# A change to a kernel

A Trainium2 kernel in raw Bass. Each change is traced through the code before it is run; then its result is given, and at the end why.

## The inputs

From the reference program:

~~~python
kernel_name = 'mk_flamingo_gated_d1_seqx_r8_a998d9'
~~~

The reference program's inputs, by name, type and shape:

~~~text
x: float32 [4, 256, 256]
ctx_1024: float32 [4, 256, 128]
g_xattn: float32 [1]
g_ffn: float32 [1]
L0_xattn_in_proj_w: float32 [256, 128]
L0_xattn_conv_w: float32 [256, 4]
L0_xattn_conv_b: float32 [256]
L0_xattn_x_proj_w: float32 [40, 256]
L0_xattn_dt_proj_w: float32 [256, 8]
L0_xattn_dt_proj_b: float32 [256]
L0_xattn_A_log: float32 [256, 16]
L0_xattn_D: float32 [256]
L0_ffn_gate_w: float32 [256, 8]
L0_ffn_w0: float32 [8, 256, 512]
L0_ffn_w1: float32 [8, 256, 512]
L0_ffn_wo: float32 [8, 512, 256]
L0_ffn_decoder_segment_ids: int32 [4, 256]
L0_ffn_decoder_positions: int32 [4, 256]
~~~

## The kernel

This version passes the check below. Parts that the changes do not touch are left out, as marked.

~~~python
from contextlib import ExitStack
import numpy as np
import concourse.bass as bass
from concourse import mybir
F32 = mybir.dt.float32
F32R = mybir.dt.float32r
I32 = mybir.dt.int32
U32 = mybir.dt.uint32
ALU = mybir.AluOpType
ACT = mybir.ActivationFunctionType
AX_X = mybir.AxisListType.X
P = 128
B, L, DX = 4, 256, 256
DM, DI, DS, DC, DR = 128, 256, 16, 4, 8
E, MH, TOPK = 8, 512, 2
TOK = B * L
NBLK = TOK // P
NQ = 2
QB = B // NQ
QT = QB * L
QBLK = QT // P
NT = NQ * DS * 2
SLOTS = (TOK * TOPK - E) // P + E
# ... lines 24 to 26 left out
TURN_X_AT, X_OUT_AT, BASE_AT, BASE_OUT_AT = (24, 36), (29, 41), (30, 42), (35, 47)
ADD_X_AT, ADD_GZ_AT, X2_OUT_AT = (48, 49), (50, 51), (55, 56)
ADD_NEXT_AT = 59
ROUTER_AT, LOGITS_AT, STATS_AT = 57, 60, (56, 57, 59)
RAW_AT, LOW_AT, ROOT_AT = 4, 3, 62
UNROLL = 6
WARM = 1
# ... lines 34 to 43 stand in the diff
C_RING = 4
def build(nc, x, ctx_1024, g_xattn, g_ffn, in_proj_w, conv_w, conv_b, x_proj_w, dt_proj_w, dt_proj_b,
          A_log, D, gate_w, w0, w1, wo, out):
    stack = ExitStack()
    with stack:
        def sb(name, shape, dt=F32):
            return stack.enter_context(nc.sbuf_tensor(name, shape, dt))
        def sem(name):
            return stack.enter_context(nc.semaphore(name))
        at_W = -(-nc.sbuf_base // 32) * 32
# ... lines 54 to 85 left out
        at_states = nc.sbuf_base
# ... lines 87 to 96 left out
        ident = sb("ident", [P, P])
        ones = sb("ones", [P, P])
        scaled_id = sb("scaled_id", [P, P])
        before = sb("before", [P, P])
# ... lines 101 to 113 left out
        rstd = sb("rstd", [P, 2, NBLK])
        nmr = sb("nmr", [P, NBLK])
        gate_sb = sb("gate_sb", [P, 2, E])
        lg = sb("lg", [P, QT])
        xproj_sb = lg[0:DR + 2 * DS, 0:DX]
        diag_D = lg[:, DX:2 * DX].rearrange("p (h e) -> p h e", h=2)
        ended = lg[:, 0:SLOTS * E].rearrange("p (s e) -> p s e", e=E)
        gc, gc_gz = sb("gc", [P, 2, E]), sb("gc_gz", [P, 2, E])
        base = sb("base", [P, NBLK, E])
        logits = sb("logits", [P, NBLK, E])
        top = sb("top", [P, NBLK, 8])
        topi = sb("topi", [P, NBLK, 8], U32)
        iota_e = sb("iota_e", [P, QBLK, E])
# ... lines 127 to 132 stand in the diff
        carry = sb("carry", [P, E, NBLK])
        upto = sb("upto", [P, E, NBLK])
# ... lines 135 to 140 stand in the diff
        iota_c = sb("iota_c", [P, 1, COLS])
        slot_f = sb("slot_f", [P, SLOTS])
# ... lines 143 to 153 stand in the diff
        gap = sb("gap", [P, NBLK])
        egap = sb("egap", [P, NBLK])
        eden = sb("eden", [P, NBLK])
        wts = sb("wts", [P, NQ, TOPK, QBLK])
        w_at = sb("w_at", [P, COLS])
        sp_exp = [dA[:, h, :] for h in range(2)] + [tapwT[:, h, :, :].rearrange("p k e -> p (k e)") for h in range(2)]
        delta, du = ([t[:, q, h, :] for q in range(NQ) for h in range(2)] for t in (delta_sb, du_sb))
        hid = dA
        def overlay(name, shape, offset):
            return nc.alloc_sbuf_tensor_at(name, shape, F32R, offset=offset)
        x_tile = [hC[:, 0, i * DX:(i + 1) * DX] for i in range(2)]
        row_hot = overlay("row_hot", [P, NQ * TOPK * QBLK, P], at_states)
# ... lines 166 to 177 stand in the diff
        dt_w = xT[:, 0, :].rearrange("p (h e) -> p h e", h=2)
        PD = [stack.enter_context(nc.psum_tensor(f"PD{i}", [P, 512], F32)) for i in range(2)]
        PU = [stack.enter_context(nc.psum_tensor(f"PU{i}", [P, 512], F32)) for i in range(2)]
        PY = stack.enter_context(nc.psum_tensor("PY", [P, 2, QT], F32))
        PZ = [stack.enter_context(nc.psum_tensor(f"PZ{i}", [P, 512], F32)) for i in range(2)]
        bank = [PD[0][:, :], PD[1][:, :], PU[0][:, :], PU[1][:, :], PY[:, 0, :], PY[:, 1, :], PZ[0][:, :], PZ[1][:, :]]
        xprojT_ps = [bank[3][:, h * 64:h * 64 + DR + 2 * DS] for h in range(2)]
        dtwT_ps = [bank[3][0:DR, (h + 1) * P:(h + 2) * P] for h in range(2)]
        gate_sum = bank[3][:, 3 * P + 8:3 * P + 8 + E]
        dt_w_ps = bank[6]
        inwT_ps = bank[0][:, 0:2 * P]
        XI = {(0, 0): bank[0], (1, 0): bank[2], (1, 1): bank[5]}
        CONV = bank[1]
        DRAW = [bank[i] for i in (6, 7, 6, 7)]
# ... lines 192 to 199 stand in the diff
        tapw_ok, ctxT_ps, ctxT_ok, ctxT_act, tapT_ps, tapT_ok = map(sem, ("tapw_ok", "ctxT_ps", "ctxT_ok", "ctxT_act", "tapT_ps", "tapT_ok"))
        smallT_ps, small_ok, Aexp_ok, Aneg_ok, sel_ok = map(sem, ("smallT_ps", "small_ok", "Aexp_ok", "Aneg_ok", "sel_ok"))
        tanh_ok, stats_ok, ln_var, rstd_ok, nmr_ok, zs_ok = map(sem, ("tanh_ok", "stats_ok", "ln_var", "rstd_ok", "nmr_ok", "zs_ok"))
        inwT_ps_ok, inwT_ok, xi_ps = map(sem, ("inwT_ps_ok", "inwT_ok", "xi_ps"))
        taps_ok = {(q, h): sem(f"taps_ok{q}{h}") for q, h in ((0, 0), (1, 0), (1, 1))}
        conv_ps, u_ok, xd_ps, dt_ok, bc_hi, bc_lo, draw_ps, abs_ok, relu_ok, sp_exp_ok, sp_ln_ok, one_plus, rest_ok = map(
            sem, ("conv_ps", "u_ok", "xd_ps", "dt_ok", "bc_hi", "bc_lo", "draw_ps", "abs_ok", "relu_ok", "sp_exp_ok", "sp_ln_ok",
                  "one_plus", "rest_ok"))
        delta_ok, du_ok = sem("delta_ok"), sem("du_ok")
        delta_ps, delta_copied, du_pool = map(sem, ("delta_ps", "delta_copied", "du_pool"))
# ... lines 210 to 216 stand in the diff
            sem, ("x2_ok", "stats2_ok", "ln_var2", "rstd2_ok", "nmr2_ok", "xn_ok", "logit_ps"))
        gc_ok, xT_turned, xT_kept, base_ps, base_kept = map(
            sem, ("gc_ok", "xT_turned", "xT_kept", "base_ps", "base_kept"))
# ... lines 220 to 226 stand in the diff
        dtwT_ok, dt_w_made, dt_w_ok, first_tap, base_ok = map(sem, ("dtwT_ok", "dt_w_made", "dt_w_ok", "first_tap", "base_ok"))
        base_pool, relu_act = sem("base_pool"), sem("relu_act")
        x_in = [sem("x_in0"), sem("x_in1")]
        xT_ps, xT_ok, g_ps, u_ps, silu_ok, hid_ok, hidT_ps, hidT_ok, hidT_split, WO_ok, WO_split, y_ps, y_sb = map(
            sem, ("xT_ps", "xT_ok", "g_ps", "u_ps", "silu_ok", "hid_ok", "hidT_ps", "hidT_ok", "hidT_split", "WO_ok", "WO_split",
                  "y_ps", "y_sb"))
        y_out = [sem("y_out0"), sem("y_out1")]
        slot_hot_ok, wts_ok, slot_w_ok, w_at_ps, w_at_ok = map(sem, ("slot_hot_ok", "wts_ok", "slot_w_ok", "w_at_ps", "w_at_ok"))
        stored = sem("stored")
        block = stack.enter_context(nc.Block())
        def whole_part(i):
            w, e, k = SPLITS[i]
# ... lines 239 to 246 left out
        def _(sp):
# ... lines 248 to 254 left out
            for i, gv in enumerate((g_xattn, g_ffn)):
                sp.dma_start(gates[:, i:i + 1], gv.rearrange("(a n) -> a n", a=1).to_broadcast((P, 1))).then_inc(ld["gates"], 16)
# ... lines 257 to 276 left out
            sp.wait_ge(hc_done, NT - 1)
            sp.wait_ge(exp_done, NT)
            sp.wait_ge(dbu_done, NT)
            load_WO(0)
            load_WO(1)
            sp.wait_ge(last_hc, 1)
# ... lines 283 to 291 left out
        def _(pool):
            pool.memset(ident[:, :], 0.0).then_inc(consts, 1)
# ... lines 294 to 298 left out
            pool.tensor_tensor(sel[:, :], ident[:, BC_HI:BC_HI + 2 * DS], ident[:, BC_LO:BC_LO + 2 * DS], ALU.add).then_inc(sel_ok, 1)
            pool.memset(ones[:, :], 1.0).then_inc(consts, 1)
# ... lines 301 to 323 left out
            for h in range(2):
                pool.tensor_scalar(diag_D[:, h, :], ident[:, :], cols[:, 2, h:h + 1], None, ALU.mult).then_inc(diag_ok, 1)
# ... lines 326 to 328 left out
            def drive_input(c):
                pool.wait_ge(delta_copied, c - 1)
                pool.wait_ge(u_ok, 2 * NQ)
                pool.tensor_tensor(du[c], delta[c], u[:, c // 2, c % 2, :], ALU.mult).then_inc(du_pool, 1)
            def lower(i):
                pool.wait_ge(W_hi_ok, i + 1)
                pool.tensor_tensor(lo_part(i), whole_part(i), hi_part(i), ALU.subtract).then_inc(W_lo_pool, 1)
            def times_C(at, end):
                for n in range(at, end):
# ... lines 338 to 342 left out
                    pool.tensor_tensor(hC[:, n % 2, :], states[:, n % RING, :], C_rep[:, pair % C_RING, :], ALU.mult).then_inc(hc_done, 1)
                    if n in SPLIT_AT:
                        lower(SPLIT_AT.index(n))
            times_C(0, DU_AT[0])
            drive_input(2)
# ... lines 348 to 357 stand in the diff
            def x_gather(s):
                if s >= 2:
                    pool.wait_ge(xT_ps, s - 1)
                pool.indirect_dma_start(out=x_tile[s % 2], out_offset=None, in_=x_rows,
                                        in_offset=bass.IndirectOffsetOnAxis(ap=x_at[:, s:s + 1], axis=0)).then_inc(x_in[s % 2], 16)
            for s in range(4):
                x_gather(s)
            pool.wait_ge(stored, 16 * NQ)
            for s in range(SLOTS):
                if s + 4 < SLOTS:
                    x_gather(s + 4)
                if s:
                    pool.wait_ge(y_out[1 - s % 2], 16 * ((s + 1) // 2))
                pool.wait_ge(y_sb, s + 1)
                pool.indirect_dma_start(out=out, out_offset=bass.IndirectOffsetOnAxis(ap=y_at[:, s:s + 1], axis=0),
                                        in_=y_tile[s % 2], in_offset=None, compute_op=ALU.add).then_inc(y_out[s % 2], 16)
        @block.scalar
        def _(act):
# ... lines 376 to 378 left out
            for v, vec in enumerate((conv_b, dt_proj_b, D)):
# ... lines 380 to 385 left out
            act.activation(ctxT[:, QB:, DC - 1:].rearrange("p b (l r) -> p b r l", r=2),
                           bank[5].rearrange("p (b r l) -> p b r l", b=QB, r=2), ACT.Copy).then_inc(ctxT_act, 1)
            act.wait_ge(tapT_ps, 1)
            act.activation(tapwT[:, 1, :, :].rearrange("p k e -> p (k e)"), bank[7], ACT.Copy).then_inc(tapT_ok, 1)
# ... lines 390 to 393 left out
            def root_first(q):
# ... lines 395 to 398 left out
                act.activation(rstd[:, 0, cut], std[:, 0, cut], ACT.Exp, scale=-0.5).then_inc(rstd_ok, 1)
            start_taps(0, 0)
            act.wait_ge(smallT_ps, 1)
            act.activation(dtwT[:, :, :].rearrange("r h e -> r (h e)"), bank[3][0:DR, P:3 * P], ACT.Copy).then_inc(dtwT_ok, 1)
# ... lines 403 to 411 left out
            def normed(blocks):
                act.wait_ge(nmr2_ok, blocks[-1] // QBLK + 1)
                for i in blocks:
                    act.activation(xn[:, i, :], xs[:, i, :], ACT.Identity, bias=nmr[:, i:i + 1],
                                   scale=rstd[:, 1, i:i + 1]).then_inc(xn_ok, 1)
# ... lines 417 to 431 left out
            def upper(i):
                act.activation(hi_part(i), whole_part(i), ACT.Copy).then_inc(W_hi_ok, 1)
# ... lines 434 to 511 left out
            def root(q):
# ... lines 513 to 516 left out
                act.activation(rstd[:, 1, cut], std[:, 1, cut], ACT.Exp, scale=-0.5).then_inc(rstd2_ok, 1)
# ... lines 518 to 551 left out
            decay(16, NT)
            act.wait_ge(exp_done, NT)
            act.preload_act_table_set("silu_and_others")
            for i in (QBLK, QBLK + 2, QBLK + 1, QBLK + 3):
                silu_z(i)
            act.preload_act_table_set("natural_log_exp_and_others")
# ... lines 558 to 573 stand in the diff
            act.preload_act_table_set("silu_and_others")
            act.wait_ge(ld["wo"], 16 * E)
            act.wait_ge(x_stored, 16 * NQ)
            act.wait_ge(stored, 16 * NQ)
            def xT_out(s, i):
# ... lines 579 to 581 left out
                act.activation(xT_hi[i].rearrange("p k t -> p (k t)"), bank[6][:, i * DX:(i + 1) * DX], ACT.Copy).then_inc(xT_ok, 1)
            def silu(s, i):
# ... lines 584 to 586 left out
                act.activation(hid[:, i, :], bank[i][:, :], ACT.Silu).then_inc(silu_ok, 1)
            def hidT_out(s, i):
# ... lines 589 to 591 left out
                act.activation(hidT_hi[:, :, :].rearrange("p k t -> p (k t)"), bank[4 + i], ACT.Copy).then_inc(hidT_ok, 1)
            def WO_out(s, i):
                expert = act.value_load(slot_tab[0:1, bass.ds(s, 1)], min_val=0, max_val=E - 1)
                if not (isinstance(s, int) and s < 2):
                    act.wait_ge(y_ps, s - 1)
                for h in range(2):
                    cut = slice(2 * h, 2 * h + 2)
                    act.activation(WO_hi[i][:, cut, :].rearrange("p k n -> p (k n)"),
                                   WO[:, bass.ds(expert, 1), cut, :].rearrange("p o k n -> p (o k n)"), ACT.Copy).then_inc(WO_ok, 1)
# ... lines 601 to 615 left out
            act.wait_ge(slots_ok, 1)
# ... lines 617 to 632 left out
        def _(pe):
# ... lines 634 to 640 left out
            for h in range(2):
                mm = pe.transpose(inwT_ps[:, h * P:(h + 1) * P], inw[:, h, :], ident[:, :])
            mm.then_inc(inwT_ps_ok, 1)
            pe.wait_ge(tapw_ok, DC)
            for k in range(DC):
                mm = pe.transpose(bank[7][:, k * P:(k + 1) * P], tapw[:, 1, k, :], ident[:, :])
# ... lines 647 to 658 left out
            for h in range(2):
                mm = pe.transpose(xprojT_ps[h], xproj_sb[:, :].rearrange("k (e h) -> k h e", h=2)[:, h, :], ident[0:DR + 2 * DS, 0:DR + 2 * DS])
# ... lines 661 to 663 left out
            for h in range(2):
                mm = pe.matmul(dt_w_ps[:, h * DI:(h + 1) * DI], xproj_sb[0:DR, :].rearrange("k (e h) -> k h e", h=2)[:, h, :],
# ... lines 666 to 668 left out
            for k in range(DC):
                mm = pe.matmul(CONV.rearrange("p (b l) -> p b l", b=QB), tapwT[:, 1, k, :],
                               ctxT[:, 0:QB, k:k + L], start=(k == 0), stop=(k == DC - 1))
            mm.then_inc(conv_ps, 1)
            def x_dbl(q):
                for h in range(2):
                    mm = pe.matmul(XD[q], xprojT[:, h, :], u[:, q, h, :], start=(h == 0), stop=(h == 1))
                mm.then_inc(xd_ps, 1)
            def delta_raw(c):
                q, to = divmod(c, 2)
                for h in range(2):
                    pe.wait_ge(u_ok, 2 * q + h + 1)
                    mm = pe.matmul(DRAW[c], dt_w[:, h, to * P:(to + 1) * P], u[:, q, h, :], start=(h == 0), stop=(h == 1))
# ... lines 682 to 689 left out
            for k in range(2):
                mm = pe.matmul(gate_sum, ones[:, :], gate_sb[:, k, :], start=(k == 0), stop=(k == 1))
# ... lines 692 to 714 left out
            def through(at, end):
                for n in range(at, end):
                    ahead = n // 2 + 2
                    if ahead < NT // 2 and n % 2 == 0:
                        spread_C(ahead)
                    sum_states(n)
                    if ahead + 1 < NT // 2 and n % 2 == 0:
                        spread_B(ahead + 1)
            def delta_sum(c):
# ... lines 724 to 728 left out
                pe.matmul(DRAW[c], ident[:, :], sp_ln[c], start=False, stop=True).then_inc(delta_ps, 1)
            def turn_x(q):
# ... lines 731 to 734 left out
                for k in range(2):
                    for r in range(QBLK):
                        mm = pe.transpose(PZ[k][:, r * P:(r + 1) * P], x_cols[:, q * QBLK + r, k, :], ident[:, :])
                    mm.then_inc(xT_turned, 1)
            def base_logits(q):
                pe.wait_ge(xT_kept, 2 * q + 2)
                pe.wait_ge(gc_ok, 1)
                for r in range(QBLK):
                    for k in range(2):
                        mm = pe.matmul(PZ[0][:, r * E:(r + 1) * E], xT[:, k, r * P:(r + 1) * P], gc[:, k, :], start=(k == 0), stop=(k == 1))
                mm.then_inc(base_ps, 1)
            def add_x(q, r):
                if q:
                    pe.wait_ge(x2_ok, r + 1)
                    if r:
                        pe.wait_ge(logits_ok, 2)
                else:
                    pe.wait_ge(base_kept, NQ)
                for l in range(2):
                    pe.matmul(PZ[r][:, l * DX:(l + 1) * DX], ident[:, :], xs[:, q * QBLK + 2 * r + l, :], start=(l == 0), stop=False)
            def add_gz(q, r):
                pe.wait_ge(gz_ok, 2 * q + 2)
                x2 = PZ[r][:, :].rearrange("p (l e h) -> p l h e", l=2, h=2)
                for l in range(2):
                    for h in range(2):
                        mm = pe.matmul(x2[:, l, h, :], z_cols[:, q * QBLK + 2 * r + h, l, :], scaled_id[:, :], start=False, stop=(l == 1 and h == 1))
                mm.then_inc(x2_ps, 1)
            def router(q):
                pe.wait_ge(gc_ok, 3)
                for h in range(2):
# ... lines 765 to 767 left out
                    for r in range(QBLK):
                        at = h * 64 + r * E
                        mm = pe.matmul(LOGITS[q][h][:, at:at + E], z_cols[:, q * QBLK + 2 * (r // 2) + h, r % 2, :],
                                       gc_gz[:, h, :], start=True, stop=True)
                    mm.then_inc(logit_ps, 1)
            def ranks():
# ... lines 774 to 781 stand in the diff
            pe.wait_ge(gc_ok, 1)
            spread_C(0)
            pe.wait_ge(relu_ok, 1)
            pe.wait_ge(abs_ok, 1)
            delta_raw(2)
# ... lines 787 to 792 left out
            through(0, RAW_AT)
# ... lines 794 to 807 left out
            at = BASE_AT[1] + 1
            for r in range(QB):
                through(at, ADD_X_AT[r] + 1)
                add_x(0, r)
                at = ADD_X_AT[r] + 1
            for r in range(QB):
                through(at, ADD_GZ_AT[r] + 1)
                add_gz(0, r)
                at = ADD_GZ_AT[r] + 1
            through(at, ROUTER_AT + 1)
            router(0)
            at = ROUTER_AT + 1
# ... lines 820 to 836 stand in the diff
            pe.wait_ge(c_ok, NT // 2)
            ranks()
            pe.wait_ge(neg_ok, 2)
            pe.wait_ge(gz_ok, 2 * NQ)
            pe.wait_ge(logits_ok, 2 * NQ)
# ... lines 842 to 848 stand in the diff
                if j % 4 == 0:
# ... lines 850 to 860 stand in the diff
                if not (isinstance(s, int) and s < 1):
                    pe.wait_ge(xT_split, s)
                for k in range(2):
                    mm = pe.transpose(bank[6][:, i * DX + k * P:i * DX + (k + 1) * P], x_tile[i][:, k * P:(k + 1) * P], ident[:, :])
                mm.then_inc(xT_ps, 1)
            def product(hi, lo, dest, i, expert, done, split=None):
                terms = [(x, w, k) for x, w in ((xT_hi, hi), (xT_hi, lo), (xT_lo, hi)) for k in range(2)]
                for n, (x, w, k) in enumerate(terms):
                    if split is not None and n == 4:
                        pe.wait_ge(xT_split, split)
                    mm = pe.matmul(dest[i][:, :], x[i][:, k, :], w[:, bass.ds(expert, 1), k, :].rearrange("p o m -> p (o m)"),
                                   start=(n == 0), stop=(n == len(terms) - 1))
                mm.then_inc(done, 1)
# ... lines 874 to 882 left out
            def hid_turn(s, i):
# ... lines 884 to 888 left out
                for k in range(4):
                    mm = pe.transpose(bank[4 + i][:, k * P:(k + 1) * P], hid[:, i, k * P:(k + 1) * P], ident[:, :])
                mm.then_inc(hidT_ps, 1)
            def down(s, i):
# ... lines 893 to 896 left out
                for n, (x, w) in enumerate(((hidT_hi, WO_hi[i]), (hidT_hi, WO_lo[i]), (hidT_lo, WO_hi[i]))):
# ... lines 898 to 901 left out
                    for k in range(4):
                        mm = pe.matmul(bank[7][:, i * DX:(i + 1) * DX], x[:, k, :], w[:, k, :],
                                       start=(n == 0 and k == 0), stop=(n == 2 and k == 3))
                mm.then_inc(y_ps, 1)
            def expert_of(s):
                return pe.value_load(slot_tab[0:1, bass.ds(s, 1)], min_val=0, max_val=E - 1)
            def step(s, i, loaded, turn=True, nxt=True):
                if nxt:
                    follows = expert_of(s + 1)
                if turn:
                    x_turn(s + 2, i, loaded)
                hid_turn(s, i)
                if nxt:
                    gate(s + 1, 1 - i, follows)
                    up(s + 1, 1 - i, follows)
                down(s, i)
# ... lines 918 to 927 stand in the diff
            with pe.Fori(0, (SLOTS - 5) // UNROLL) as t:
                for j in range(UNROLL):
                    step(UNROLL * t + (2 + j), j % 2, 8 * UNROLL * t + (48 + 16 * (j // 2)))
            step(SLOTS - 3, 0, 16 * ((SLOTS + 1) // 2))
            last = expert_of(SLOTS - 1)
            hid_turn(SLOTS - 2, 1)
            gate(SLOTS - 1, 0, last)
            down(SLOTS - 2, 1)
            up(SLOTS - 1, 0, last)
            step(SLOTS - 1, 0, 0, turn=False, nxt=False)
        @block.vector
        def _(dve):
# ... lines 940 to 942 left out
            for k in range(DC):
                dve.tensor_scalar(tapw[:, 1, k, :], inw[:, 1, :], convw[:, 1, k:k + 1], None, ALU.mult).then_inc(tapw_ok, 1)
            dve.wait_ge(ctxT_ps, 2 * QB)
            dve.tensor_copy(ctxT[:, 0:QB, DC - 1:].rearrange("p b (l r) -> p b r l", r=2),
                            bank[4].rearrange("p (b r l) -> p b r l", b=QB, r=2)).then_inc(ctxT_ok, 1)
            dve.memset(xprojT[:, :, 0:BC_HI], 0.0).then_inc(small_ok, 1)
            def first_stats(q):
# ... lines 950 to 958 left out
                dve.tensor_scalar(vare[:, 0, cut], mv[:, 0, cut, 1], EPS, None, ALU.add).then_inc(stats_ok, 1)
            def first_mean(q):
                cut = slice(q * QBLK, (q + 1) * QBLK)
                dve.wait_ge(rstd_ok, q + 1)
                dve.scalar_tensor_tensor(out=nmr[:, cut], in0=mv[:, 0, cut, 0], scalar=-1.0, in1=rstd[:, 0, cut],
                                         op0=ALU.mult, op1=ALU.mult).then_inc(nmr_ok, 1)
            def taps(q, h):
# ... lines 966 to 968 left out
                for back in range(1, DC):
                    if back > 1:
                        dve.wait_ge(taps_ok[q, h], back - 1)
                    dve.scalar_tensor_tensor(out=q_u[:, :, back:], in0=xi[:, :, 0:L - back], scalar=convw[:, h, DC - 1 - back:DC - back],
                                             in1=q_u[:, :, back:], op0=ALU.mult, op1=ALU.add).then_inc(taps_ok[q, h], 1)
# ... lines 974 to 978 left out
            def centred_gate():
                dve.wait_ge(smallT_ps, 2)
                dve.wait_ge(small_ok, 3)
                dve.scalar_tensor_tensor(out=gc[:, :, :], in0=gate_sum.rearrange("p (o e) -> p o e", o=1).to_broadcast((P, 2, E)), scalar=-1.0 / DX,
                                         in1=gate_sb[:, :, :], op0=ALU.mult, op1=ALU.add).then_inc(gc_ok, 1)
# ... lines 984 to 1037 left out
            def through(at, end):
                for n in range(at, end):
                    if n + 1 < NT:
                        drive(n + 1)
                    scan(n)
# ... lines 1043 to 1056 left out
            def variance(q):
# ... lines 1058 to 1063 left out
                dve.tensor_scalar(vare[:, 1, cut], mv[:, 1, cut, 1], EPS, None, ALU.add).then_inc(stats2_ok, 1)
            def normed(q):
                cut = slice(q * QBLK, (q + 1) * QBLK)
                dve.wait_ge(rstd2_ok, q + 1)
                dve.scalar_tensor_tensor(out=nmr[:, cut], in0=mv[:, 1, cut, 0], scalar=-1.0, in1=rstd[:, 1, cut],
                                         op0=ALU.mult, op1=ALU.mult).then_inc(nmr2_ok, 1)
            steps = [0]
            def link(ins):
                ins.then_inc(route, 1)
                steps[0] += 1
                dve.wait_ge(route, steps[0])
            def mark(ins):
                ins.then_inc(route, 1)
                steps[0] += 1
                return steps[0]
            def need(step):
                dve.wait_ge(route, step)
            def logits_of(q):
                cut = slice(q * QBLK, (q + 1) * QBLK)
                dve.wait_ge(base_kept, q + 1)
                for h in range(2):
# ... lines 1085 to 1087 left out
                    dve.tensor_tensor(logits[:, cut, :].rearrange("p t e -> p (t e)"), LOGITS[q][h][:, h * 64:h * 64 + QBLK * E],
                                      (logits if h else base)[:, cut, :].rearrange("p t e -> p (t e)"), ALU.add).then_inc(logits_ok, 1)
# ... lines 1090 to 1097 left out
            def chosen_two(found):
                which = iota_e[:, :, :].rearrange("p (o t) e -> p o t e", o=1).to_broadcast((P, NQ, QBLK, E))
                need(found)
                for k in range(TOPK):
                    chosen = mark(dve.tensor_tensor(hot[:, :, k, :, :], which, topi[:, :, k:k + 1].rearrange("p (q t) o -> p q t o", q=NQ).to_broadcast((P, NQ, QBLK, E)), ALU.is_equal))
                need(chosen)
                dve.tensor_tensor(mask[:, :, :].rearrange("p e (q t) -> p q t e", q=NQ), hot[:, :, 0, :, :], hot[:, :, 1, :, :], ALU.add).then_inc(mask_ok, 1)
                dve.wait_ge(mask_ok, 1)
                dve.tensor_tensor_scan(upto[:, :, :].rearrange("p e t -> p (e t)"), carry[:, :, :].rearrange("p e t -> p (e t)"),
                                       mask[:, :, :].rearrange("p e t -> p (e t)"), 0.0, ALU.mult, ALU.add).then_inc(mask_sum, 1)
            def lower(parts):
                for i in parts:
# ... lines 1110 to 1124 stand in the diff
                tiled = mark(dve.tensor_reduce(tiles[:, :], over[:, :, :], AX_X, ALU.add))
                row_stat(7)
                need(tiled)
                ends = mark(dve.tensor_tensor_scan(tile_end[:, :], ones[:, 0:E], tiles[:, :], 0.0, ALU.mult, ALU.add))
                dve.wait_ge(stats2_ok, 2 * QBLK + 1 + QBLK)
                dve.bn_aggr(mv[:, 1, 4, :], stats[:, 1, 4, :]).then_inc(stats2_ok, 1)
                need(ends)
# ... lines 1132 to 1137 stand in the diff
                need(placed)
                at_all = rank[:, :, :].rearrange("p (q t) e -> p q (t e)", q=NQ)
                for k in range(TOPK):
                    chosen = mark(dve.tensor_tensor(picked[:, :, k, :, :].rearrange("p q t e -> p q (t e)"), hot[:, :, k, :, :].rearrange("p q t e -> p q (t e)"), at_all, ALU.mult))
                dve.bn_aggr(mv[:, 1, 7, :], stats[:, 1, 7, :]).then_inc(stats2_ok, 1)
                need(chosen)
                summed = mark(dve.tensor_reduce(rank_f[:, :, :, :].rearrange("p q k t -> p (q k t)"), picked[:, :, :, :, :].rearrange("p q k t e -> p (q k t) e"), AX_X, ALU.add))
                dve.wait_ge(stats2_ok, 2 * QBLK + 1 + 2 * QBLK)
                dve.tensor_scalar(vare[:, 1, QBLK:], mv[:, 1, QBLK:, 1], EPS, None, ALU.add).then_inc(stats2_ok, 1)
# ... lines 1147 to 1168 stand in the diff
            drive_input(1)
            drive(1)
            through(1, LOW_AT)
            rows_lo(1)
            first_mean(1)
            through(LOW_AT, 8)
            rounding(2)
            through(8, 14)
            rounding(3)
            through(14, GATE_AT[0])
            gated(0, 0)
            through(GATE_AT[0], GATE_AT[1])
            gated(0, 1)
            through(GATE_AT[1], STATS_AT[0])
            row_stats(0, 0)
            through(STATS_AT[0], STATS_AT[1])
            row_stats(0, 1)
            through(STATS_AT[1], STATS_AT[2])
# ... lines 1187 to 1193 stand in the diff
            dve.tensor_tensor(hC[:, 1, :], states[:, (NT - 1) % RING, :], C_rep[:, (NT // 2 - 1) % C_RING, :], ALU.mult).then_inc(last_hc, 1)
# ... lines 1195 to 1207 stand in the diff
            by_q = lambda t: t[:, :].rearrange("p (q t) -> p q t", q=NQ)
            link(dve.tensor_scalar(wts[:, :, 0, :], by_q(eden), tg[:, 1:2], None, ALU.mult))
            link(dve.tensor_tensor(wts[:, :, 1, :], wts[:, :, 0, :], by_q(egap), ALU.mult))
            of_wts = wts[:, :, :, :].rearrange("p q k t -> p (q k t)")
            dve.tensor_copy(w_hi[:, :], of_wts).then_inc(w_hi_ok, 1)
            dve.wait_ge(w_hi_ok, 1)
# ... lines 1214 to 1235 stand in the diff
                                  xT_hi[i].rearrange("p k t -> p (k t)"), ALU.subtract).then_inc(xT_split, 1)
            def hidden(s, i):
                dve.wait_ge(silu_ok, s + 1)
                dve.wait_ge(u_ps, s + 1)
                dve.tensor_tensor(hid[:, i, :], bank[2 + i][:, :], hid[:, i, :], ALU.mult).then_inc(hid_ok, 1)
            def split_hidT(s, i):
                dve.wait_ge(hidT_ok, s + 1)
                dve.tensor_tensor(hidT_lo[:, :, :].rearrange("p k t -> p (k t)"), bank[4 + i],
                                  hidT_hi[:, :, :].rearrange("p k t -> p (k t)"), ALU.subtract).then_inc(hidT_split, 1)
            def split_WO(s, i):
                expert = dve.value_load(slot_tab[0:1, bass.ds(s, 1)], min_val=0, max_val=E - 1)
# ... lines 1247 to 1253 left out
            dve.wait_ge(w_at_ps, 1)
            dve.tensor_copy(w_at[:, :], bank[5][:, 0:COLS]).then_inc(w_at_ok, 1)
            dve.wait_ge(w_at_ok, 1)
            dve.tensor_tensor(w_at[:, :], w_at[:, :], bank[5][:, COLS:2 * COLS], ALU.add).then_inc(w_at_ok, 1)
# ... lines 1258 to 1289 left out
~~~

## The check

Each version is built for the chip and then run in the instruction-level simulator with its race detector on. The run must end, and the outputs must be finite and agree with the reference within bounds. A version can fail by a data race, a semaphore race, a deadlock, NaN or inf, wrong values, a read of memory that it has not written, or a refusal by the build. The simulator fills memory that was never written with NaN and refuses most reads of bytes that still belong to an earlier tile. The race detector takes semaphore waits and drains, with what follows from them, as order. Queue order serves between TensorE's matmuls and transposes, except in the row-tile case below; on another engine it does not order a compute instruction's write after an earlier compute instruction's read, whatever the distance. It also counts as data races, when nothing orders them, two engines on one PSUM bank and 32-partition quadrant, reads included; two matmuls from different row tiles of one tiling mode into one bank and quadrant; and two Pool instructions in which different Q7 cores both read or both write the same 16 partitions, the cores being counted from each operand's start partition. A wait on an engine's compute instruction covers its earlier compute instructions. Most reads of SBUF or PSUM bytes last written under another tensor's name are refused, padding included.

## Change 1, to the kernel above

~~~diff
--- before.py
+++ after.py
@@ -34,10 +34,10 @@
 SPLITS = tuple((w, e, k) for w, experts in ((1, range(6)), (0, range(E)), (1, range(6, E))) for e in experts for k in range(2))
 SPLIT_AT = tuple(range(4, 58, 3))
 EARLY = len(SPLIT_AT)
-UPPER_AT = (56, 57, 59, 60, 62)
-POOL_SPLITS = tuple(range(EARLY, EARLY + 4)) + tuple(range(EARLY + 9, EARLY + 12))
-PE_SPLITS = tuple(range(EARLY + 5, EARLY + 9))
-DVE_SPLITS = (EARLY + 4,) + tuple(range(EARLY + 12, len(SPLITS)))
+UPPER_AT = (50, 53, 56, 57, 59, 60, 62)
+POOL_SPLITS = tuple(range(EARLY, EARLY + 4))
+PE_SPLITS = tuple(range(EARLY + 6, EARLY + 11))
+DVE_SPLITS = tuple(range(EARLY + 4, EARLY + 6)) + tuple(range(EARLY + 11, len(SPLITS)))
 COLS = SLOTS + SLOTS % 2
 BC_HI, BC_LO = 32, 64
 RING = 4
@@ -127,6 +127,7 @@
         result_id = sb("result_id", [P, NQ, TOPK, QBLK])
         iota_row = sb("iota_row", [P, P])
         spare_id = sb("spare_id", [P, 1])
+        at_hot = -(-nc.sbuf_base // 32) * 32
         hot = sb("hot", [P, NQ, TOPK, QBLK, E])
         mask = sb("mask", [P, E, NBLK])
         rank = sb("rank", [P, NBLK, E])
@@ -135,6 +136,7 @@
         iota_k = sb("iota_k", [P, E, NBLK])
         over = sb("over", [P, E, NBLK])
         tiles = sb("tiles", [P, E])
+        past_hot = nc.sbuf_base
         tile_end = sb("tile_end", [P, E])
         first_slot = sb("first_slot", [P, E])
         iota_s = sb("iota_s", [P, SLOTS, E])
@@ -143,11 +145,9 @@
         slot_tab = sb("slot_tab", [P, SLOTS], I32)
         picked = sb("picked", [P, NQ, TOPK, QBLK, E])
         rank_f = sb("rank_f", [P, NQ, TOPK, QBLK])
-        rank_i = sb("rank_i", [P, NQ, TOPK, QBLK], I32)
-        row_i = sb("row_i", [P, NQ, TOPK, QBLK], I32)
-        row_f = sb("row_f", [P, NQ, TOPK, QBLK])
-        tile_i = sb("tile_i", [P, NQ, TOPK, QBLK], I32)
-        slot_of = sb("slot_of", [P, NQ * TOPK * QBLK])
+        rank_i = sb("rank_i", [P, NQ, TOPK, QBLK], U32)
+        row_i = sb("row_i", [P, NQ, TOPK, QBLK], U32)
+        tile_i = sb("tile_i", [P, NQ, TOPK, QBLK], U32)
         spare = sb("spare", [P, COLS])
         y_at = sb("y_at", [P, COLS], U32)
         x_at = sb("x_at", [P, COLS], U32)
@@ -166,12 +166,12 @@
         slot_w = overlay("slot_w", [P, 2, NQ * TOPK * QBLK, COLS], at_dA)
         w_hi, w_lo = (overlay(name, [P, NQ * TOPK * QBLK], at_dA + (6 + i) * 512) for i, name in enumerate(("w_hi", "w_lo")))
         slot_id = overlay("slot_id", [P, NQ * TOPK * QBLK, COLS], at_hC + 2 * DX * 4)
-        xT_hi_t = overlay("xT_hi", [P, 2, 2, P], at_states + QT * 4)
-        xT_lo_t = overlay("xT_lo", [P, 2, 2, P], at_states)
+        xT_hi, xT_lo = ([overlay(n + str(i), [P, 2, P], at) for i, at in enumerate((at_hot + k * 2 * P * 4, at_states + k * QT * 4))]
+                        for k, n in enumerate(("xT_hi", "xT_lo")))
+        assert past_hot - at_hot >= 4 * P * 4
         hidT_hi, hidT_lo = (overlay(n, [P, 4, P], at_states + b * QT * 4) for n, b in (("hidT_hi", 2), ("hidT_lo", 3)))
         WO_hi, WO_lo = ([overlay(f"{n}{i}", [P, 4, DX], at + b * 4 * DX * 4) for i, at in enumerate((at_u, at_xs))]
                         for n, b in (("WO_hi", 0), ("WO_lo", 1)))
-        xT_hi, xT_lo = ([t[:, i, :, :] for i in range(2)] for t in (xT_hi_t, xT_lo_t))
         W0_hi, W1_hi = overlay("W0_hi", [P, E, 2, MH], at_W0_hi), overlay("W1_hi", [P, E, 2, MH], at_W1_hi)
         W0_lo, W1_lo = overlay("W0_lo", [P, E, 2, MH], at_W), overlay("W1_lo", [P, E, 2, MH], at_W + E * 2 * MH * 4)
         y_tile = [lg[:, i * DX:(i + 1) * DX] for i in range(2)]
@@ -192,8 +192,9 @@
         XD = [bank[i][0:BC_LO + 2 * DS, :] for i in (4, 7)]
         DEC, BCR = bank[0:2], bank[2:4]
         LOGITS, RANKS = ((bank[7], bank[7]), (bank[0], bank[1])), bank[2]
+        COUNT = bank[5]
         TABLE = bank[3]
-        SPLIT = [bank[i] for i in (4, 0, 1, 4)]
+        SPLIT = [bank[i] for i in (4, 0, 1, 7, 4)]
         x_rows = nc.dram_tensor("x_rows", [TOK, DX], F32, kind="Internal").ap()
         ld = {n: sem("ld_" + n) for n in ("ctx", "inw", "convw", "small", "cols", "gate", "A", "x0", "x1", "gates", "w0", "w1", "wo")}
         consts = sem("consts")
@@ -210,7 +211,7 @@
         dec_clear, b_ps, c_ps, c_ok = sem("dec_clear"), sem("b_ps"), sem("c_ps"), sem("c_ok")
         diag_ok, gz_ok, x2_ps, logits_ok = sem("diag_ok"), sem("gz_ok"), sem("x2_ps"), sem("logits_ok")
         exp_done, dbu_done, scan_done, hc_done, y_done = map(sem, ("exp_done", "dbu_done", "scan_done", "hc_done", "y_done"))
-        row_f_ok = sem("row_f_ok")
+        row_i_ok = sem("row_i_ok")
         x_stored, row_hot_ok, slot_id_ok, table_ps, y_at_ok, x_at_ok = map(
             sem, ("x_stored", "row_hot_ok", "slot_id_ok", "table_ps", "y_at_ok", "x_at_ok"))
         x2_ok, stats2_ok, ln_var2, rstd2_ok, nmr2_ok, xn_ok, logit_ps = map(
@@ -220,7 +221,7 @@
         route, mask_ok, rank_ps, egap_ok, slots_ok = map(
             sem, ("route", "mask_ok", "rank_ps", "egap_ok", "slots_ok"))
         W_hi_ok, W_lo_pool, W_lo_dve, xT_split = map(sem, ("W_hi_ok", "W_lo_pool", "W_lo_dve", "xT_split"))
-        W_lo_ps, W_lo_act, last_hc, mask_sum = map(sem, ("W_lo_ps", "W_lo_act", "last_hc", "mask_sum"))
+        W_lo_ps, W_lo_act, last_hc, mask_sum, count_ps = map(sem, ("W_lo_ps", "W_lo_act", "last_hc", "mask_sum", "count_ps"))
         w_hi_ok, w_lo_ok = sem("w_hi_ok"), sem("w_lo_ok")
         gap_ok = sem("gap_ok")
         neg_ok = sem("neg_ok")
@@ -348,10 +349,7 @@
             times_C(DU_AT[0], DU_AT[1])
             drive_input(3)
             times_C(DU_AT[1], NT - 1)
-            for i in POOL_SPLITS[:4]:
-                lower(i)
-            pool.wait_ge(row_f_ok, 1)
-            for i in POOL_SPLITS[4:]:
+            for i in POOL_SPLITS:
                 lower(i)
             pool.wait_ge(x_stored, 16 * NQ)
             pool.wait_ge(x_at_ok, 1)
@@ -558,16 +556,16 @@
             act.wait_ge(b_ps, NT // 2)
             act.wait_ge(c_ps, NT // 2)
             normed(range(QBLK))
+            for i in range(EARLY + len(UPPER_AT), EARLY + 9):
+                upper(i)
             x2_out(2)
             x2_out(3)
-            for i in range(EARLY + len(UPPER_AT), EARLY + 9):
+            for i in range(EARLY + 9, len(SPLITS)):
                 upper(i)
             root(1)
             normed(range(QBLK, NBLK))
             act.wait_ge(gap_ok, 1)
             act.activation(egap[:, :], gap[:, :], ACT.Exp).then_inc(egap_ok, 1)
-            for i in range(EARLY + 9, len(SPLITS)):
-                upper(i)
             for j in range(len(PE_SPLITS)):
                 act.wait_ge(W_lo_ps, j + 1)
                 act.activation(lo_part(PE_SPLITS[j]), SPLIT[j], ACT.Copy).then_inc(W_lo_act, 1)
@@ -774,8 +772,8 @@
                 pe.wait_ge(mask_ok, 1)
                 pe.matmul(RANKS[:, 0:E * NBLK], before[:, :], mask[:, :, :].rearrange("p e t -> p (e t)"), start=True, stop=False)
                 pe.wait_ge(mask_sum, 1)
-                pe.matmul(RANKS[:, 0:E * NBLK], ones[:, :], upto[:, :, :].rearrange("p e t -> p (e t)"), start=False, stop=False)
-                pe.matmul(RANKS[:, E * NBLK:E * NBLK + E], ones[:, :], upto[:, :, NBLK - 1], start=False, stop=True).then_inc(rank_ps, 1)
+                pe.matmul(COUNT[:, 0:E], ones[:, :], upto[:, :, NBLK - 1], start=True, stop=True).then_inc(count_ps, 1)
+                pe.matmul(RANKS[:, 0:E * NBLK], ones[:, :], upto[:, :, :].rearrange("p e t -> p (e t)"), start=False, stop=True).then_inc(rank_ps, 1)
             pe.wait_ge(sel_ok, 1)
             pe.wait_ge(consts, 7)
             spread_B(0)
@@ -820,17 +818,17 @@
             through(at, ADD_NEXT_AT + 1)
             add_x(1, 0)
             through(ADD_NEXT_AT + 1, NT)
-            add_x(1, 1)
             def low_part(j):
                 i = PE_SPLITS[j]
                 pe.wait_ge(W_hi_ok, i + 1)
-                if j >= 3:
-                    pe.wait_ge(W_lo_act, j - 2)
+                if j == 4:
+                    pe.wait_ge(W_lo_act, 1)
                 pe.matmul(SPLIT[j], ident[:, :], whole_part(i), start=True, stop=False)
                 pe.matmul(SPLIT[j], neg_id[:, :], hi_part(i).bitcast(F32), start=False, stop=True).then_inc(W_lo_ps, 1)
             pe.wait_ge(scan_done, NT)
             pe.wait_ge(W_hi_ok, 1)
             router(1)
+            add_x(1, 1)
             for r in range(QB):
                 add_gz(1, r)
             pe.wait_ge(dbu_done, NT)
@@ -842,7 +840,7 @@
             for j in range(3):
                 low_part(j)
             for _ in range(WARM):
-                pe.matmul(bank[5], ident[:, :], W1_hi[:, 0, 0, :].bitcast(F32), start=True, stop=True)
+                pe.matmul(TABLE, ident[:, :], W1_hi[:, 0, 0, :].bitcast(F32), start=True, stop=True)
             pe.wait_ge(slot_id_ok, 1)
             n = NQ * TOPK * QBLK
             for j in range(n):
@@ -850,11 +848,13 @@
                     pe.wait_ge(row_hot_ok, j // 4 + 1)
                 mm = pe.matmul(TABLE[:, 0:COLS], row_hot[:, j, :], slot_id[:, j, :], start=(j == 0), stop=(j == n - 1))
             mm.then_inc(table_ps, 1)
-            low_part(3)
-            pe.wait_ge(slot_w_ok, 2)
-            for j in range(n):
-                mm = pe.matmul(bank[5][:, 0:2 * COLS].rearrange("p (i s) -> p i s", i=2), row_hot[:, j, :], slot_w[:, :, j, :], start=(j == 0), stop=(j == n - 1))
-            mm.then_inc(w_at_ps, 1)
+            for j in range(3, 5):
+                low_part(j)
+            def weight_table():
+                pe.wait_ge(slot_w_ok, 2)
+                for j in range(n):
+                    mm = pe.matmul(bank[5][:, 0:2 * COLS].rearrange("p (i s) -> p i s", i=2), row_hot[:, j, :], slot_w[:, :, j, :], start=(j == 0), stop=(j == n - 1))
+                mm.then_inc(w_at_ps, 1)
             pe.wait_ge(slots_ok, 1)
             def x_turn(s, i, loaded):
                 pe.wait_ge(x_in[i], loaded)
@@ -918,10 +918,13 @@
             first = expert_of(0)
             x_turn(0, 0, 16)
             pe.wait_ge(W_lo_pool, EARLY + len(POOL_SPLITS))
-            pe.wait_ge(W_lo_dve, len(DVE_SPLITS))
-            pe.wait_ge(W_lo_act, len(PE_SPLITS))
+            pe.wait_ge(W_lo_act, 4)
+            pe.wait_ge(W_lo_dve, 2)
             gate(0, 0, first)
             x_turn(1, 1, 16)
+            weight_table()
+            pe.wait_ge(W_lo_act, len(PE_SPLITS))
+            pe.wait_ge(W_lo_dve, len(DVE_SPLITS))
             up(0, 0, first)
             step(0, 0, 32)
             step(1, 1, 32)
@@ -1110,15 +1113,15 @@
                     dve.wait_ge(W_hi_ok, i + 1)
                     dve.tensor_tensor(lo_part(i), whole_part(i), hi_part(i), ALU.subtract).then_inc(W_lo_dve, 1)
             def rows_hot(j):
-                rf = row_f[:, :, :, :].rearrange("p q k t -> p (q k t)")[:, 4 * j:4 * j + 4].rearrange("p (n o) -> p n o", o=1).to_broadcast((P, 4, P))
+                rf = row_i[:, :, :, :].rearrange("p q k t -> p (q k t)")[:, 4 * j:4 * j + 4].rearrange("p (n o) -> p n o", o=1).to_broadcast((P, 4, P))
                 ri = iota_row[:, :].rearrange("p (o r) -> p o r", o=1).to_broadcast((P, 4, P))
-                dve.wait_ge(row_f_ok, 1)
+                dve.wait_ge(row_i_ok, 1)
                 dve.tensor_tensor(row_hot[:, 4 * j:4 * j + 4, :], ri, rf, ALU.is_equal).then_inc(row_hot_ok, 1)
             def places():
                 n = NQ * TOPK * QBLK
-                dve.wait_ge(rank_ps, 1)
+                dve.wait_ge(count_ps, 1)
                 dve.wait_ge(consts, 16)
-                count = RANKS[:, E * NBLK:E * NBLK + E].rearrange("p (e o) -> p e o", o=1).to_broadcast((P, E, NBLK))
+                count = COUNT[:, 0:E].rearrange("p (e o) -> p e o", o=1).to_broadcast((P, E, NBLK))
                 exceeded = mark(dve.tensor_tensor(over[:, :, :], count, iota_k[:, :, :], ALU.is_gt))
                 row_stat(6)
                 need(exceeded)
@@ -1132,6 +1135,7 @@
                 starts = mark(dve.tensor_tensor(first_slot[:, :], tile_end[:, :], tiles[:, :], ALU.subtract))
                 dve.bn_aggr(mv[:, 1, 5, :], stats[:, 1, 5, :]).then_inc(stats2_ok, 1)
                 need(starts)
+                dve.wait_ge(rank_ps, 1)
                 placed = mark(dve.scalar_tensor_tensor(out=rank[:, :, :].rearrange("p t e -> p e t"), in0=first_slot[:, :].rearrange("p (e o) -> p e o", o=1).to_broadcast((P, E, NBLK)),
                                                        scalar=float(P), in1=RANKS[:, 0:E * NBLK].rearrange("p (e t) -> p e t", e=E), op0=ALU.mult, op1=ALU.add))
                 dve.bn_aggr(mv[:, 1, 6, :], stats[:, 1, 6, :]).then_inc(stats2_ok, 1)
@@ -1147,22 +1151,19 @@
                 need(summed)
                 whole = mark(dve.tensor_copy(rank_i[:, :, :, :], rank_f[:, :, :, :]))
                 need(whole)
-                in_tile = mark(dve.tensor_scalar(row_i[:, :, :, :], rank_i[:, :, :, :], P - 1, None, ALU.bitwise_and))
+                dve.tensor_scalar(row_i[:, :, :, :], rank_i[:, :, :, :], P - 1, None, ALU.bitwise_and).then_inc(row_i_ok, 1)
                 slots = mark(dve.tensor_scalar(tile_i[:, :, :, :], rank_i[:, :, :, :], P.bit_length() - 1, None, ALU.logical_shift_right))
-                need(in_tile)
-                dve.tensor_copy(row_f[:, :, :, :], row_i[:, :, :, :]).then_inc(row_f_ok, 1)
                 need(slots)
-                link(dve.tensor_copy(slot_of[:, :], tile_i[:, :, :, :].rearrange("p q k t -> p (q k t)")))
                 wide = lambda t: t.rearrange("p (n o) -> p n o", o=1).to_broadcast((P, n, COLS))
-                dve.tensor_tensor(slot_w[:, 0, :, :], iota_c[:, :, :].to_broadcast((P, n, COLS)), wide(slot_of[:, :]), ALU.is_equal).then_inc(slot_hot_ok, 1)
+                dve.tensor_tensor(slot_w[:, 0, :, :], iota_c[:, :, :].to_broadcast((P, n, COLS)), wide(tile_i[:, :, :, :].rearrange("p q k t -> p (q k t)")), ALU.is_equal).then_inc(slot_hot_ok, 1)
+                normed(1)
+                dve.wait_ge(rstd2_ok, NQ)
+                dve.tensor_tensor(gap[:, :], gap[:, :], rstd[:, 1, :], ALU.mult).then_inc(gap_ok, 1)
                 rows_hot(0)
                 dve.wait_ge(slot_hot_ok, 1)
                 dve.tensor_tensor(slot_id[:, :, :], slot_w[:, 0, :, :].bitcast(F32), wide(result_id[:, :, :, :].rearrange("p q k t -> p (q k t)")), ALU.mult).then_inc(slot_id_ok, 1)
                 for j in range(1, 4):
                     rows_hot(j)
-                normed(1)
-                dve.wait_ge(rstd2_ok, NQ)
-                dve.tensor_tensor(gap[:, :], gap[:, :], rstd[:, 1, :], ALU.mult).then_inc(gap_ok, 1)
             drive(0)
             scan(0)
             delta_sum(1)
@@ -1187,7 +1188,9 @@
             variance(0)
             through(STATS_AT[2], LOGITS_AT)
             logits_of(0)
-            through(LOGITS_AT, NT)
+            through(LOGITS_AT, NT - 1)
+            normed(0)
+            through(NT - 1, NT)
             dve.wait_ge(c_ok, NT // 2)
             dve.wait_ge(y_done, NT - 2)
             dve.wait_ge(scan_done, NT)
@@ -1195,13 +1198,25 @@
             best_two(0)
             gated(1, 0)
             gated(1, 1)
-            normed(0)
-            lower(DVE_SPLITS[:1])
             logits_of(1)
             chosen_two(best_two(1))
             link(dve.tensor_tensor(gap[:, :], top[:, :, 1], top[:, :, 0], ALU.subtract))
             row_stats(1, 0)
             places()
+            link(dve.tensor_tensor(ended[:, :, :], iota_s[:, :, :],
+                                   tile_end[:, :].rearrange("p (o e) -> p o e", o=1).to_broadcast((P, SLOTS, E)), ALU.is_ge))
+            expert = mark(dve.tensor_reduce(slot_f[:, :], ended[:, :, :], AX_X, ALU.add))
+            dve.wait_ge(table_ps, 1)
+            dve.tensor_scalar(x_at[:, :], TABLE[:, 0:COLS], -1.0, 0.0, ALU.add, ALU.max).then_inc(x_at_ok, 1)
+            need(expert)
+            expert = mark(dve.tensor_scalar(slot_f[:, :], slot_f[:, :], float(E - 1), None, ALU.min))
+            empty = mark(dve.tensor_scalar(spare[:, :], TABLE[:, 0:COLS], 0.0, spare_id[:, 0:1], ALU.is_equal, ALU.mult))
+            need(expert)
+            dve.tensor_copy(slot_tab[:, :], slot_f[:, :]).then_inc(slots_ok, 1)
+            need(empty)
+            dve.scalar_tensor_tensor(out=y_at[:, :], in0=TABLE[:, 0:COLS], scalar=-1.0, in1=spare[:, :],
+                                     op0=ALU.add, op1=ALU.add).then_inc(y_at_ok, 1)
+            lower(DVE_SPLITS[:2])
             dve.wait_ge(egap_ok, 1)
             link(dve.tensor_scalar(eden[:, :], egap[:, :], 1.0, None, ALU.add))
             link(dve.reciprocal(eden[:, :], eden[:, :]))
@@ -1214,22 +1229,11 @@
             dve.tensor_tensor(w_lo[:, :], of_wts, w_hi[:, :], ALU.subtract).then_inc(w_lo_ok, 1)
             wide_w = lambda t: t[:, :].bitcast(F32).rearrange("p (n o) -> p n o", o=1).to_broadcast((P, NQ * TOPK * QBLK, COLS))
             hot_w = slot_w[:, 0, :, :].bitcast(F32)
-            dve.wait_ge(table_ps, 1)
-            link(dve.tensor_scalar(spare[:, :], TABLE[:, 0:COLS], 0.0, spare_id[:, 0:1], ALU.is_equal, ALU.mult))
-            dve.scalar_tensor_tensor(out=y_at[:, :], in0=TABLE[:, 0:COLS], scalar=-1.0, in1=spare[:, :],
-                                     op0=ALU.add, op1=ALU.add).then_inc(y_at_ok, 1)
-            dve.wait_ge(y_at_ok, 1)
-            dve.tensor_scalar(x_at[:, :], y_at[:, :], TOK - 1, None, ALU.bitwise_and).then_inc(x_at_ok, 1)
             dve.wait_ge(w_lo_ok, 1)
             dve.tensor_tensor(slot_w[:, 1, :, :], hot_w, wide_w(w_lo), ALU.mult).then_inc(slot_w_ok, 1)
             dve.wait_ge(slot_w_ok, 1)
             dve.tensor_tensor(slot_w[:, 0, :, :], hot_w, wide_w(w_hi), ALU.mult).then_inc(slot_w_ok, 1)
-            link(dve.tensor_tensor(ended[:, :, :], iota_s[:, :, :],
-                                   tile_end[:, :].rearrange("p (o e) -> p o e", o=1).to_broadcast((P, SLOTS, E)), ALU.is_ge))
-            link(dve.tensor_reduce(slot_f[:, :], ended[:, :, :], AX_X, ALU.add))
-            link(dve.tensor_scalar(slot_f[:, :], slot_f[:, :], float(E - 1), None, ALU.min))
-            dve.tensor_copy(slot_tab[:, :], slot_f[:, :]).then_inc(slots_ok, 1)
-            lower(DVE_SPLITS[1:])
+            lower(DVE_SPLITS[2:])
             def split_x(s, i):
                 dve.wait_ge(xT_ok, s + 1)
                 dve.tensor_tensor(xT_lo[i].rearrange("p k t -> p (k t)"), bank[6][:, i * DX:(i + 1) * DX],
~~~

### Trace

1. Diff, in order.
   - Split tables: `UPPER_AT` gains 50 and 53; Pool gets parts 18-21, DVE 22-23 and 29-31, PE 24-28.
   - `at_hot`/`past_hot` bracket `hot` to `tiles`. `row_i`, `tile_i`, `rank_i` become U32; `row_f` and `slot_of` go.
   - `xT_hi`/`xT_lo` overlays move. `COUNT` = bank 5; `SPLIT` = banks 4,0,1,7,4.
   - New `row_i_ok`, `count_ps`. Pool loses its `row_f_ok` wait. ACT moves uppers ahead of `root(1)`.
   - PE: ranks split over two banks, `add_x(1,1)` later, warm matmul into bank 3, `low_part(3..4)`, and `weight_table()` moved after `gate(0)` and `x_turn(1)`.
   - DVE: integer operands used directly, `normed(0)` earlier, slot table and `x_at`/`y_at` ahead of the weights.

2. Split counts. EARLY = len(range(4,58,3)) = 18. SPLITS is W1 experts 0-5 (0-11), W0 (12-27), W1 experts 6-7 (28-31). W0 lows end with Pool 18-21, DVE 22-23, PE 24-27. The waits `W_lo_pool >= 22`, `W_lo_act >= 4`, `W_lo_dve >= 2` cover W0 for `gate(0)`, if the left-out body of `gate` takes W0. All 32 are covered before `up(0)` by `W_lo_act >= 5` and `W_lo_dve >= 5`.

3. `UPPER_AT` 50 and 53 lie before 55, the last SPLIT_AT value. Does part 18 get its increment before parts 16 and 17? Pool's `lower(i)` waits only on the count `W_hi_ok >= i+1`. The ACT loop placing the early uppers is left out, so this remains open.

4. Space of the new overlay: hot 512 B, then mask, rank, carry, upto, iota_k, over at 256 B each, tiles 32 B: 2080 B. The assertion needs 2048. xT_hi0 is at at_hot, xT_lo0 at +1024. Their old readers are DVE's in `chosen_two()` and `places()`, before `slots_ok`, which ACT awaits, and PE's rank matmuls, before `xT_ps` on the same engine. Closed for slot 0.

5. xT_hi1 is at at_states, 1024 B; xT_lo1 at at_states+2048. `row_hot` is [P,16,128] at at_states, 512 B per j, so xT_hi1 covers j = 0,1 and xT_lo1 covers j = 4,5. This matters in step 10.

6. Banks. COUNT in bank 5: PE reaches it after `mask_sum`, itself after DVE's `gated(1,*)`, and after `gz_ok >= 4`. DVE reads it after `count_ps`; `weight_table` waits `slot_w_ok`, later on DVE. The RANKS group in bank 2 is not disturbed by a start flag in bank 5, since the Trainium skill (PSUM) limits clearing to one bank and its written quadrants. DVE reads RANKS after `rank_ps`.

7. SPLIT[3] in bank 7: `low_part(3)` waits for upper(27), issued on ACT after `x2_out(3)`, which drains PZ[1]. Bank 4 reuse by `low_part(4)` waits `W_lo_act >= 1`. Banks 0 and 1 were read by `logits_of(1)`, covered by `logits_ok >= 4`. `gate(0)` in bank 0 follows `W_lo_act >= 4`. The warm matmul in bank 3 precedes TABLE's start=True. `add_x(1,1)` keeps its `x2_ok` and `logits_ok` waits.

8. Integer operands. The Vector engine converts U32 stream values to fp32; ranks are far below 2^24. The shift and mask keep U32 on both sides. `x_at` is max(TABLE-1, 0), a valid row. `y_at_ok` now follows `x_at_ok`; the scatter waits `y_sb`, which depends on DVE's later `hidden(0)` through the hidden product. No fault found.

9. Does moved `normed(0)` block the last scan? It needs `rstd2_ok >= 1`; ROOT_AT is 62 and variance(0) came earlier on DVE. The placement fits, though the ACT loop itself is left out.

10. Now the moved block. PE issues `x_turn(0)`, `gate(0)`, `x_turn(1)`, then `weight_table()`, whose 16 matmuls read `row_hot[:, j, :]` and `slot_w[:, :, j, :]`. Before the change these reads preceded every x_turn and gate, so waits on `xT_ps` or `g_ps` covered them. Now they do not.

11. What may write these operands? `slot_w` is overlaid at `at_dA`: 2*16*24*4 = 3072 B. `hid = dA`, and `silu(0,0)` writes `hid[:, 0, :]`, 2048 B from the start of dA, taking at_dA as its offset. Its input is bank 0, finished by `gate(0)`. Its natural release is `g_ps >= 1`, an increment issued before `weight_table`. ACT can therefore overwrite `slot_w` while PE reads it. `hidden(0)` waits `u_ps`, which is late enough, but silu comes first.

12. Likewise `xT_out(1,1)` writes xT_hi1 over row_hot j = 0,1. `xT_ps >= 2` comes from `x_turn(1)`, before `weight_table`. Can another chain delay it? `x_turn(2)` waits `xT_split >= 2`, which needs xT_hi1 written, and `hid_turn(0)` follows it; so `xT_out(1)` cannot sit behind `hidT_out(0)`. Only an explicit wait on `w_at_ps`, `w_at_ok` or `u_ps` would order it. No printed ACT line has one; the wait lines of `xT_out` and `silu` are left out. The old order gave no need for one.

13. Can it hang? `x_turn(1)` waits `xT_split >= 1` before `weight_table` increments `w_at_ps`. DVE has a top-level `dve.wait_ge(w_at_ps, 1)`. If `split_x(0,0)` is issued after that wait, PE and DVE wait on each other. Whether its call stands earlier is in left-out lines, so a deadlock is possible but undetermined.

14. Ranking. The overlap of `slot_w` with `hid`, and of `row_hot` with xT_hi1, lost its order when the matmuls moved behind `gate(0)` and `x_turn(1)`. Two engines then touch the same SBUF with no printed wait between them. The deadlock of step 13 comes second, because it hangs on an unseen call order; the count question of step 3 would also be a race. The forecast is a data race on SBUF between ACT's writes and PE's weight-table reads.

Verdict before the run: it fails with a data race (chance of passing: 30 in 100).

### Result

The version read memory that it had not written, or went out of bounds.

~~~text
RuntimeError: Attempt to read data for sbuf tensor slot_w_50 (id: 78) accessed memory that's potentially conflicting with
  - dA (line 50, 
~~~

## Trying a fix

Steps 11 and 12 found it. The reader named, slot_w_50 (id 78), is PE's weight-table operand; dA, allocated at line 50, is `hid`, written by `silu(0)`. `xT_out(1)` has the same slip over `row_hot`. Both need `w_at_ps` on ACT, which leaves `gate(0)` ahead of the table.

~~~diff
--- before.py
+++ after.py
@@ -578,4 +578,6 @@
                 if not (isinstance(s, int) and s < 2):
                     act.wait_ge(u_ps, s - 1)
+                if isinstance(s, int) and s == 1:
+                    act.wait_ge(w_at_ps, 1)
                 act.activation(xT_hi[i].rearrange("p k t -> p (k t)"), bank[6][:, i * DX:(i + 1) * DX], ACT.Copy).then_inc(xT_ok, 1)
             def silu(s, i):
@@ -583,4 +585,6 @@
                 if not (isinstance(s, int) and s < 2):
                     act.wait_ge(hidT_ps, s - 1)
+                if isinstance(s, int) and s == 0:
+                    act.wait_ge(w_at_ps, 1)
                 act.activation(hid[:, i, :], bank[i][:, :], ACT.Silu).then_inc(silu_ok, 1)
             def hidT_out(s, i):
~~~

`w_at_ps` comes from the last weight matmul, so both ACT writes follow every read; `split_x(1)` follows through `xT_ok`. `xT_out(0)` stays free, so `x_turn(1)` can still get `xT_split >= 1`. PE reached the table, so the DVE order of step 13 likely does not deadlock. The risk is an unseen ACT order or a second hidden fault, such as the part counts of step 3. Chance of passing: 82 in 100.

The patched version passed the check.

The run confirms that `w_at_ps` on ACT removes the refusal without a deadlock; the patched version was not run on a chip. It cures the fault and gives up the overlap of `silu(0)`, `xT_out(1)` and whatever ACT issues behind them with the weight table. DVE's `hot_w` reads `slot_w` too, and the wait covers both. Neither hunk was tested alone, and the order of the two calls on ACT is in left-out lines.

## Why change 1 failed

The check's rule decides: most reads of bytes last written under another tensor's name are refused, this one among them. Before the change the weight matmuls stood ahead of every `x_turn` and `gate`, and their `slot_w_ok` wait covered DVE's `hot_w` reads. The change also placed `lower(DVE_SPLITS[:2])` before those reads, so `W_lo_dve >= 2` does not cover them. It moved the weight matmuls behind `gate(0)`, so nothing printed holds `silu(0)` back until `slot_w` has been read. That `silu(0)` is released by `g_ps` is inferred, since its wait line is left out.

A chip could be harmed: the engines are independent processors that only semaphores order, so routing weights could be replaced by activations. The chip case was not run.

The trace in hindsight. Step 11 found the cause: "ACT can therefore overwrite `slot_w` while PE reads it". Step 14 went wrong by calling this only "a data race on SBUF". It left out the check's own rule on names: `slot_w` and `dA` are separate names on the same bytes, so silu landing first gives a refusal.

Step 2 rightly accepted `W_lo_dve >= 2` for the W0 parts, but it did not ask what the older, larger count had also covered: DVE's `hot_w` reads, which now stand after `lower(DVE_SPLITS[:2])`.

The overlap in step 12 is ordered in the patched version by the wait in `xT_out`, though no run shows what that wait does alone. The deadlock of step 13 is ruled out, since the patched version keeps the printed PE order and its run ended. As for step 3, the patch leaves the split tables as they were, and the run showed no race.

To carry over. When reads of an overlay are moved behind the work whose completion releases the next owner of its bytes, or a wait count is lowered, list every reader the old order covered. If the two owners have different tensor names, expect this check to refuse the read when the new owner's write lands first.
